# A change to a kernel

A Trainium2 kernel in raw Bass. Each change is traced through the code before it is run; then its result is given, and at the end why.

## The inputs

From the reference program:

~~~python
kernel_name = 'mk_adaln_ffn_d2_seqx_r2_a3fd0e'
~~~

The reference program's inputs, by name, type and shape:

~~~text
x: float32 [32, 128, 2048]
itok_B_3_7: int32 [32]
itok_B_0_7: int32 [32]
itok_B_2182_4065: int32 [32]
_lenS: int32 [32]
L0_cond_A: float32 [8, 2048, 16]
L0_cond_B: float32 [8, 16, 2048]
L0_ffn_up: float32 [16, 128, 512]
L0_ffn_down: float32 [16, 512, 128]
L0_ffn_perm: int32 [2048]
L1_cond_W_sess: float32 [8, 128, 256]
L1_cond_b_sess: float32 [8, 256]
L1_cond_W2: float32 [256, 128]
L1_cond_b2: float32 [128]
L1_ffn_qweight: int32 [2048, 1536]
L1_ffn_weight_scale: float32 [2048, 1]
L1_ffn_weight_zero_point: float32 [2048, 1]
L1_ffn_bias: float32 [2048]
~~~

## The kernel

This version passes the check below. Parts that the changes do not touch are left out, as marked.

~~~python
from contextlib import ExitStack
import numpy as np
import concourse.bass as bass
from concourse import mybir
F32 = mybir.dt.float32
F32R = mybir.dt.float32r
BF16 = mybir.dt.bfloat16
F16 = mybir.dt.float16
I32 = mybir.dt.int32
I8 = mybir.dt.int8
ALU = mybir.AluOpType
ACT = mybir.ActivationFunctionType
P = 128
B, C, D = 32, 128, 2048
NA, R = 8, 16
H, M = 16, 512
NS, HID = 8, 256
NK = D // P
GB = 4
GT = GB * C
NG = B // GB
HQ = 4
NQ = H // HQ
MT = M // P
KG = 7 * R
NIT = NQ * NG
STEPS = NIT * HQ
UNROLL = 8
LAST = STEPS // UNROLL
# ... lines 30 to 35 stand in the diff
HD = D // 2
PRODUCTS = 7
SLOTS = PRODUCTS * HK
SUMS = ((1, 0, 1), (0,), (2, 3, 1), (3,), (0, 3, 0), (1, 3, 0), (0, 2, 0))
# ... lines 40 to 44 left out
RAWS = 8
QF = 4
# ... lines 47 to 51 left out
def step_loop(engine, body, tail):
    for k in range(UNROLL):
        body(0, k, k // HQ + AHEAD)
    with engine.Fori(1, (NG - AHEAD) // 2) as i:
        for k in range(UNROLL):
            body(i, k, 2 * i + (k // HQ + AHEAD))
    with engine.Fori((NG - AHEAD) // 2, LAST) as i:
# ... lines 59 to 62 left out
def stage0_order(chunk, select, weights):
    pairs = {2: (0, 1), 3: (2,), 4: (3, 4), 5: (5, 6), 6: (7,)}
    for n in range(AHEAD * HQ):
# ... lines 66 to 78 stand in the diff
        def sb(ctx, name, shape, dt):
            return ctx.enter_context(nc.sbuf_tensor(name, shape, dt))
        g_dram = nc.dram_tensor("g_parts", [H, 3, R, NA, M], BF16).ap()
        bx_dram = nc.dram_tensor("bx_parts", [NG, P, GT], BF16).ap()
        ws_dram = nc.dram_tensor("ws_parts", [NS * C + 1, 2 * HID], F32).ap()
        y_dram = nc.dram_tensor("y_rows", [NIT, P, HQ, GT], F32).ap()
        x1_dram = nc.dram_tensor("x1_rows", [NG * D, GT], F32).ap()
        tot_dram = nc.dram_tensor("y_tot", [B * P], F32).ap()
        qhalf = qw.rearrange("k (h n) -> (k h) n", h=2)
        ident_sb = sb(top, "ident_sb", [P, P], F32)
        rows_sb = sb(top, "rows_sb", [P, 2], F32)
# ... lines 90 to 103 left out
        bias_v = sb(st01, "bias_v", [P, 2, B], F32)
# ... lines 105 to 107 left out
        gw = sb(st01, "gw", [P, HQ, NA, M], BF16)
        bxw = sb(st01, "bxw", [P, 2, GT], BF16)
        xt = sb(st01, "xt", [P, 2, HQ, GT], F32)
        psum = top.enter_context(nc.psum_tensor("psum", [P, 8, 512], F32))
        s_small = sem("small_loaded")
# ... lines 113 to 119 stand in the diff
        s_xcu = sem("x_chunk_used")
        s_draw = sem("down_loaded")
        s_dpart = sem("down_part_made")
        s_gmm = sem("g_product")
        s_ghi = sem("g_high")
        s_gmid = sem("g_middle")
# ... lines 126 to 134 stand in the diff
        s_wsp = sem("w_split")
        s_wst = sem("w_stored")
        s_dhi = sem("down_high")
# ... lines 138 to 154 left out
        ad_i = sb(st0, "ad_i", [P, B], I32)
        se_i = sb(st0, "se_i", [P, B], I32)
# ... lines 157 to 174 left out
        yt = sb(st1, "y_turned", [P, HQ, P], F32)
        sx_idx = sb(st1, "step_x_idx", [P, 2, HQ], I32)
        sw_idx = sb(st1, "step_w_idx", [P, 2, GB], I32)
# ... lines 178 to 190 stand in the diff
        stc.close()
        stq = ExitStack()
        qraw = sb(stq, "qraw", [P, 3, HD], I32)
# ... lines 194 to 198 left out
        DN, TX, YP, TY = (psum[:, b, :] for b in range(4, 8))
# ... lines 200 to 205 left out
        s_seen = sem("pool_waited")
# ... lines 207 to 232 left out
        part = sb(st2, "part", [P, NB, GT], F32)
# ... lines 234 to 264 left out
        s_xz = sem("zero_part_added")
        s_act_seen = sem("scalar_waited")
# ... lines 267 to 273 stand in the diff
            if x < 0 and x >= -HK and not first:
                return 32 * pr - 16 + x + HK, 0, 2 * pr - 2, x + HK
            if 0 <= x < HK and not first:
                return 32 * pr - 8 + x, 1, 2 * pr - 1, x
            if last:
# ... lines 279 to 298 left out
        def wait_slot_used(eng, pr, x):
            p, kk = divmod(x % SLOTS, HK)
            before = x // SLOTS
            if kk < HK - 1:
                eng.wait_ge(s_yu, (HK - 1) * PRODUCTS * (pr + before) + (HK - 1) * p + kk + 1)
# ... lines 304 to 311 stand in the diff
                eng.wait_ge(s_ytail[n], 16 * UNROLL // 2)
            for par in range(2):
                eng.wait_ge(s_x1st[par], 16 * HQ * NIT // 2)
        def enter_stage1(eng):
            eng.wait_ge(s_ph1, 4)
# ... lines 317 to 323 stand in the diff
                    row = row if isinstance(row, int) else sp.snap(row)
                    wait(sp, s_xcu, 2 * (HQ * g + c) + h - 1)
                    sp.dma_start(xch[:, h, :, :],
                                 xT[bass.ds(row, KC // 2 * P), :].rearrange("(k p) t -> p k t", p=P)).then_inc(s_xc[h], 16)
            def load_up(n):
                wait(sp, s_gmm, n - 1)
                sp.dma_start(up_sb[:, n % 2, :, :].rearrange("p h m -> p (h m)"),
                             up[:, n * 2 * M:(n + 1) * 2 * M]).then_inc(s_up[n % 2], 16)
            def load_down(q, dst):
# ... lines 333 to 342 left out
            def load_bx(g, par, free, stored):
                g = g if isinstance(g, int) else sp.snap(g)
                if not (isinstance(stored, int) and stored == 0):
                    wait(sp, s_bst1, stored)
                    sp.sem_inc(s_sp_seen, 1)
                wait(sp, s_u, free)
                sp.dma_start(bxw[:, par, :],
                             bx_dram[bass.ds(g, 1), :, :].rearrange("o p m -> (o p) m")).then_inc(s_bld1[par], 16)
            for q in range(NQ):
                for hq in range(HQ):
                    h = q * HQ + hq
                    wait(sp, s_u, 2 * (STEPS // NQ * q - HQ + 1 + hq) if q else 0)
                    if h % 2 == 0:
                        sp.wait_ge(s_gst[h // 2 % 2], 48 * (h // 4 + 1))
                    for rep in range(4):
                        parts, lo, n = ((0, 2), 2 * R * rep, 2 * R) if rep < 3 else ((2, 3), 6 * R, R)
                        sp.dma_start(gw[lo:lo + n, hq, :, :].rearrange("p a m -> p (a m)"),
                                     g_dram[h, parts[0]:parts[1], :, :, :].rearrange("x r a m -> (x r) (a m)")).then_inc(s_gld[hq], 16)
                def iteration(j, par):
                    it = NG * q + 2 * j + par
                    ahead = q == 0 and not (isinstance(j, int) and j == NG // 2 - 1)
                    if ahead:
                        for c in range(1 if isinstance(it, int) and it == 0 else 0, HQ):
# ... lines 366 to 379 stand in the diff
                    iteration(j, 0)
                    iteration(j, 1)
                if q + 1 < NQ:
                    if q == 0:
                        sp.wait_ge(s_bst1, 64 * (NG - AHEAD))
                    else:
                        sp.wait_ge(s_dld, HQ * (q + 1))
                    load_down(q + 1, draw)
                iteration(NG // 2 - 1, 0)
                iteration(NG // 2 - 1, 1)
            sp.wait_ge(s_ph2, 4)
            wait_stage1_stores(sp)
            def load_raws(pr, x, first):
                p, kk = divmod(x, HK)
                for m, which in enumerate(SUMS[p][:2]):
                    n = raw_number(x) + m
                    k = kk + HK * (which % 2)
                    it = 2 * pr + which // 2 + NG * (k // HQ)
                    it = it if isinstance(it, int) else sp.snap(it)
                    if not (first and n < RAWS):
                        sp.wait_ge(s_ysp, SLOTS * pr + raw_slot(n - RAWS) + 1)
                    sp.dma_start(y_raw[n % RAWS],
                                 y_dram[bass.ds(it, 1), :, k % HQ, :].rearrange("o p t -> (o p) t")).then_inc(s_raw[n % RAWS], 16)
            def load_x1(event):
# ... lines 404 to 406 left out
                wait(sp, s_o, f - 3)
                sp.dma_start(x1r[:, n % 4, :], x1_dram[bass.ds(row, P), :]).then_inc(s_x1l[n % 4], 16)
            def load_pair(pr, first=False):
                for x in range(SLOTS):
                    load_raws(pr, x, first)
                    if first and x == 4:
                        for n in range(4):
                            sp.dma_start(tot_dram.rearrange("(b i t) -> i b t", i=4, t=B)[n, :, :],
                                         yturn[n * B:(n + 1) * B, :]).then_inc(s_yst2, 16)
                    if first and x == 10:
                        sp.wait_ge(s_yst2, 64)
                        sp.dma_start(sum_sb[:].rearrange("p g t -> p (g t)"),
                                     tot_dram.rearrange("(o t) -> o t", o=1).broadcast_to([P, B * P])).then_inc(s_sum, 16)
# ... lines 420 to 422 left out
            sp.wait_ge(s_tot, 4)
            load_pair(0, True)
            with sp.Fori(1, NP) as pr:
                load_pair(pr)
            for x in range(-4, HK):
                load_x1(final(NP, x, False, True))
            for n in range(4):
# ... lines 430 to 440 stand in the diff
                nc.gpsimd.tensor_copy(sx_idx[:, par, :], x_idx[:, bass.ds(it, 1), :].rearrange("p o h -> p (o h)")).then_inc(s_idx, 1)
                pool.wait_ge(s_idx, n)
                pool.sem_inc(s_seen, 1)
                for hq in range(HQ):
                    nc.gpsimd.indirect_dma_start(
                        xt[:, par, hq, :], None, xT[:],
                        bass.IndirectOffsetOnAxis(ap=sx_idx[:, par, hq:hq + 1], axis=0)).then_inc(s_xld[par], 16)
            def gather_w(it, par, n):
                nc.gpsimd.tensor_copy(sw_idx[:, par, :], w_idx[:, bass.ds(it, 1), :].rearrange("p o h -> p (o h)")).then_inc(s_idx, 1)
                pool.wait_ge(s_idx, n)
                pool.sem_inc(s_seen, 1)
                for b in range(GB):
                    nc.gpsimd.indirect_dma_start(
                        ws[:, par, b, :, :].rearrange("p x h -> p (x h)").bitcast(F32), None, ws_dram[:],
                        bass.IndirectOffsetOnAxis(ap=sw_idx[:, par, b:b + 1], axis=0)).then_inc(s_wld[par], 16)
            def scatter_x1(it, par, hq):
                pool.wait_ge(s_x1, HQ * it + hq + 1)
                pool.sem_inc(s_seen, 1)
                nc.gpsimd.indirect_dma_start(
                    x1_dram[:], bass.IndirectOffsetOnAxis(ap=sx_idx[:, par, hq:hq + 1], axis=0),
                    xt[:, par, hq, :], None).then_inc(s_x1st[par], 16)
            pool.sem_inc(s_ph1, 1)
# ... lines 463 to 467 left out
            def down_parts(q, hq):
                pool.wait_ge(s_draw, 16 * (q + 1))
                nc.gpsimd.tensor_copy(dwt[:, hq, 0, :, :].rearrange("p m d -> p (m d)"), draw[:, hq, :]).then_inc(s_dpart, 1)
                pool.wait_ge(s_dpart, (q - 1) * HQ + hq + 1)
                nc.gpsimd.tensor_tensor(dwt[:, hq, 1, :, :].rearrange("p m d -> p (m d)"), draw[:, hq, :],
                                        dwt[:, hq, 0, :, :].rearrange("p m d -> p (m d)").bitcast(F32),
# ... lines 474 to 484 stand in the diff
                pool.sem_inc(s_seen, 1)
                nc.gpsimd.tensor_tensor(bx_sb[:], bx_sb[:], bxp[:, 0, :], ALU.subtract).then_inc(s_bmid, 1)
                pool.wait_ge(s_bmid, 3 * g + 2)
                pool.sem_inc(s_seen, 1)
                nc.gpsimd.tensor_copy(bxp[:, 1, :], bx_sb[:]).then_inc(s_bmid, 1)
                pool.wait_ge(s_bmid, 3 * g + 3)
                pool.sem_inc(s_seen, 1)
# ... lines 492 to 502 stand in the diff
                    if quad is not None and quad + 1 < NQ:
                        down_parts(quad + 1, hq)
                if not (isinstance(it, int) and it >= NIT - 2):
                    pool.wait_ge(s_tx, HQ * (it + 1))
                    pool.wait_ge(s_x1st[par], 16 * HQ * ((it - par) // 2 + 1))
                    pool.sem_inc(s_seen, 1)
                    gather_x(it + 2, par, 2 * it + 4)
                if not (isinstance(it, int) and it == NIT - 1):
                    wait(pool, s_m1, HQ * it)
                    pool.sem_inc(s_seen, 1)
                    gather_w(it + 1, 1 - par, 2 * it + 5 if not (isinstance(it, int) and it >= NIT - 2) else 2 * NIT)
            def gather_q(r):
# ... lines 515 to 518 left out
                nc.gpsimd.indirect_dma_start(
                    qraw[:, r % 3, :], None, qhalf[:],
                    bass.IndirectOffsetOnAxis(ap=qidx[:, half, HK * upper + kk:HK * upper + kk + 1], axis=0)).then_inc(s_q[r % 3], 16)
            for q in range(NQ):
                def pair(j):
                    for par in range(2):
                        it = NG * q + 2 * j + par
                        final = isinstance(j, int) and j == NG // 2 - 1
                        iteration(it, par, q if final and par == 1 else None,
                                  it + AHEAD if q == 0 and not final else None)
                pair(0)
                with pool.Fori(1, NG // 2 - 1) as j:
                    pair(j)
                if q == NQ - 1:
                    pool.wait_ge(s_dld, H)
                    for r in range(3):
                        gather_q(r)
                pair(NG // 2 - 1)
            pool.sem_inc(s_ph2, 1)
# ... lines 538 to 543 left out
            def add_x1(event):
                f, half, g, n = event
                pool.wait_ge(s_zt, f + 1)
                pool.wait_ge(s_x1l[n % 4], 16 * ((f - n % 4) // 4 + 1) if isinstance(f, int) else 4 * f - 4 * (n % 4) + 16)
                nc.gpsimd.tensor_tensor(x1r[:, n % 4, :], x1r[:, n % 4, :], zt[:, n % 2, :], ALU.add).then_inc(s_xz, 1)
            def store_out(event):
# ... lines 550 to 553 left out
                pool.sem_inc(s_seen, 1)
                pool.dma_start(out[bass.ds(row, P), :], ob[:, n % 4, :]).then_inc(s_os[n % 4], 16)
            def pool_pair(pr, lo, hi, first=False, last=False):
                for t in range(lo, hi):
# ... lines 558 to 564 left out
                    event = final(pr, t - 1, first, last)
                    if event:
                        store_out(event)
            pool_pair(0, -4, SLOTS - 4, first=True)
            with pool.Fori(1, NP) as pr:
                pool_pair(pr, -4, SLOTS - 4)
# ... lines 571 to 577 stand in the diff
                pe.wait_ge(s_acol, g + 1)
                wait(pe, s_gsp, g - 1)
                for n in range(2):
# ... lines 581 to 608 stand in the diff
            adapters = ad_v[0:1, :, :].rearrange("p i b -> p (i b)")
            regs = [[pe.alloc_register(f"adapter{par}_{b}") for b in range(GB)] for par in range(2)]
            chosen = [None] * GB
            def load_adapters(it, par):
                for b in range(GB):
                    pe.reg_load(regs[par][b], adapters[:, bass.ds(it * GB + b, 1)])
            def hidden(i, k, part):
                u = U[(k + part) % 2]
                for m in range(2):
                    for b in range(GB):
                        col = (2 * part + m) * P
                        g_tile = gw[0:KG, k % HQ, bass.ds(chosen[b], 1), col:col + P].rearrange("p o m -> p (o m)")
                        mm = nc.tensor.matmul(u[:, m, b * C:(b + 1) * C], g_tile,
                                              bxw[0:KG, k // HQ, b * C:(b + 1) * C], start=True, stop=True)
                mm.then_inc(s_u, 1)
            def step(i, k, group):
# ... lines 625 to 627 left out
                def down_half(half):
                    j = UNROLL * dn[0] + dn[1]
                    par, hq = dn[1] // HQ, dn[1] % HQ
                    if half == 0:
                        if par == 0:
                            pe.wait_ge(s_dld, dn[0] // (NG // 2) * HQ + (hq + 1))
                        pe.wait_ge(s_gs, 2 * j + 2)
                        if not tx:
                            wait(pe, s_x1, j)
                    for m in range(half * MT // 2, (half + 1) * MT // 2):
                        for n, (w, a) in enumerate(((0, ah), (1, ah), (0, al))):
                            mm = nc.tensor.matmul(DN, dwt[:, hq, w, m, :], a[:, dn[1] % 2, m // 2, m % 2, :],
                                                  start=(m == 0 and n == 0), stop=(m == MT - 1 and n == 2))
                    if half == 1:
                        mm.then_inc(s_dn, 1)
                def turn_y():
                    v = UNROLL * ty[0] + ty[1]
                    pe.wait_ge(s_ym, v + 1)
                    if group is None:
                        wait(pe, s_ye, v + CREDIT)
                    else:
                        pe.wait_ge(s_bxa, HQ * group + k % HQ + 1)
                    for t in range(HQ):
                        mm = nc.tensor.transpose(TY[:, t * P:(t + 1) * P], ym[:, t * P:(t + 1) * P], ident_sb[:])
                    mm.then_inc(s_ty, 1)
                def mixer_hidden():
                    v = UNROLL * m1[0] + m1[1]
                    par, b = m1[1] // GB, m1[1] % GB
                    if b == 0:
                        pe.wait_ge(s_wld[par], 16 * GB * (m1[0] + 1))
                        pe.wait_ge(s_xl, v + GB)
# ... lines 659 to 664 left out
                    for x in range(2):
                        n = 0
                        for w, a in ((0, xch_), (1, xch_), (0, xcl_)):
                            mm = nc.tensor.matmul(u[:, x, :], ws[:, par, b, w, x * P:(x + 1) * P],
                                                  a[:, par, b, :], start=(n == 0), stop=(n == 2))
                            n += 1
                    mm.then_inc(s_m1, 1)
                def mixer_out():
                    v = UNROLL * m2[0] + m2[1]
# ... lines 674 to 681 stand in the diff
                            mm = nc.tensor.matmul(YP, w[:, x, :], a[:, x, :],
                                                  start=(n == 0), stop=(n == 5))
                            n += 1
                    mm.then_inc(s_m2, 1)
                if now:
                    if k % HQ == 0:
                        for b in range(GB):
                            chosen[b] = pe.snap(regs[k // HQ][b], min_val=0, max_val=NA - 1)
                        pe.wait_ge(s_bld1[k // HQ], 16 * (i + 1))
                    if k < HQ:
                        pe.wait_ge(s_gld[k], 64 * (i // (NG // 2) + 1))
                    wait(pe, s_gl, 2 * s)
                    hidden(i, k, 0)
                if tx:
                    j = UNROLL * tx[0] + tx[1]
                    pe.wait_ge(s_x1, j + 1)
                    wait(pe, s_xl, j)
                    for b in range(GB):
                        mm = nc.tensor.transpose(TX[:, b * C:(b + 1) * C],
                                                 xt[:, tx[1] // HQ, tx[1] % HQ, b * C:(b + 1) * C], ident_sb[:])
                    mm.then_inc(s_tx, 1)
# ... lines 703 to 705 left out
                    if earlier(i, k, 7):
                        pe.wait_ge(s_gl1, s - 6)
                    hidden(i, k, 1)
# ... lines 709 to 722 stand in the diff
                        mixer_hidden()
                    if m2:
                        mixer_out()
# ... lines 726 to 731 left out
            pe.sem_inc(s_m2, CREDIT)
            load_adapters(0, 0)
            step_loop(pe, step, 8)
            pe.sem_inc(s_ph2, 1)
            pe.wait_ge(s_ph2, 4)
            def dense_pair(pr):
                for p in range(PRODUCTS):
                    for kk in range(HK):
# ... lines 740 to 742 left out
                        for n in range(NB):
                            if kk == 0:
                                q, of = (p - 1, pr) if p else (PRODUCTS - 1, pr - 1)
                                if q in ACT_OUT:
                                    wait(pe, s_eva, NB * (3 * of + ACT_OUT[q]) + n + 1)
                                else:
                                    wait(pe, s_evd, NB * (4 * of + DVE_OUT[q]) + n + 1)
# ... lines 750 to 752 left out
                            mm = nc.tensor.matmul(psum[:, n, :], qf[:, x % QF, n * P:(n + 1) * P], yl[:, x % 4, :],
                                                  start=False, stop=kk == HK - 1, skip_group_check=True)
                            if kk == HK - 1:
                                mm.then_inc(s_acc, 1)
                            elif n == NB - 1:
                                mm.then_inc(s_yu, 1)
            dense_pair(0)
            with pe.Fori(1, NP) as pr:
# ... lines 761 to 767 stand in the diff
            act.dma_start(bs_sb[:].rearrange("p a b -> p (a b)"), b_sess[:]).then_inc(s_small, 16)
            act.dma_start(dense_sb[:].rearrange("p a b -> p (a b)"), dense[:]).then_inc(s_small, 16)
            act.dma_start(w2raw[:].rearrange("p a b -> p (a b)"), w2[:]).then_inc(s_small, 16)
            act.dma_start(wraw[:], w_sess[:].rearrange("(s c) h -> c s h", c=C)).then_inc(s_small, 16)
            def prepare(g):
                par = g % 2
                act.wait_ge(s_gmm, g + 1)
                wait(act, s_gst[par], 48 * (g // 2))
                nc.scalar.activation(gpart[:, par, 0, :, :], psum[:, 2 * par:2 * par + 2, :], ACT.Copy).then_inc(s_ghi, 1)
                act.wait_ge(s_gsp, g + 1)
# ... lines 778 to 786 stand in the diff
                    nc.scalar.activation(dwt[:, :, 0, :, :].rearrange("p h m d -> p h (m d)"), draw0[:],
                                         ACT.Copy).then_inc(s_dhi, 1)
                if (g, c) == (1, 1):
                    act.wait_ge(s_wsp, 1)
                    act.dma_start(ws_dram[0:NS * C, :].rearrange("(s c) h -> c s h", c=C),
# ... lines 792 to 798 stand in the diff
            stage0_order(chunk, select, prepare)
            act.wait_ge(s_wst, 32)
            for n in range(2):
                act.wait_ge(s_gst[n], 48 * (H // 4))
            act.sem_inc(s_ph1, 1)
            enter_stage1(act)
            def gelu(i, k, part):
                s = UNROLL * i + k
                wait(act, s_dn, s - 1)
                nc.scalar.activation(ah[:, k % 2, part, :, :], U[(k + part) % 2], ACT.Gelu)
                wait(act, s_gs, 2 * s - 1 + part)
                nc.scalar.activation(raw[:, part, :, :], U[(k + part) % 2], ACT.Gelu).then_inc(s_gl, 1)
            def step(i, k, group):
# ... lines 812 to 815 left out
                def copy_turned():
                    v = UNROLL * ty[0] + ty[1]
                    act.wait_ge(s_ty, v + 1)
                    if now:
                        wait(act, s_yst, 16 * v + CREDIT)
                    else:
                        act.wait_ge(s_gs, 2 * STEPS)
                        wait(act, y_sem, 16 * (k // 2))
                    nc.scalar.activation(y_buf, TY, ACT.Copy).then_inc(s_ye, 1)
                def mixer_gelu():
                    v = UNROLL * m1[0] + m1[1]
                    act.wait_ge(s_m1, v + 1)
                    wait(act, s_gs1, v)
# ... lines 829 to 833 left out
                def store_turned():
                    act.wait_ge(s_ye, UNROLL * ty[0] + ty[1] + 1 + CREDIT)
                    y_dst = y_dram[bass.ds(2 * ty[0] + ty[1] // GB, 1), :, :, ty[1] % GB * C:(ty[1] % GB + 1) * C]
                    act.dma_start(y_dst.rearrange("o p k t -> (o p) k t"), y_buf.rearrange("p (k t) -> p k t", t=C)).then_inc(y_sem, 16)
                def add_b2():
                    v = UNROLL * m2[0] + m2[1]
                    act.wait_ge(s_m2, v + 1 + CREDIT)
                    wait(act, s_ym, v)
                    nc.scalar.activation(yb[:], YP, ACT.Identity, bias=b2_sb[:, 0:1]).then_inc(s_yb, 1)
# ... lines 843 to 845 left out
                if tx:
                    j = UNROLL * tx[0] + tx[1]
                    act.wait_ge(s_tx, j + 1)
                    if tx[1] % HQ == 0:
                        wait(act, s_m1, j - HQ)
                    dst = xch_[:, tx[1] // HQ, :, tx[1] % HQ * P:(tx[1] % HQ + 1) * P]
                    nc.scalar.activation(dst, TX.rearrange("p (b t) -> p b t", b=GB), ACT.Copy).then_inc(s_xh, 1)
                if now:
                    act.wait_ge(s_u, 2 * s + 2)
                    gelu(i, k, 1)
# ... lines 856 to 863 stand in the diff
                        store_turned()
                    if m2:
# ... lines 866 to 873 left out
            act.sem_inc(s_ye, CREDIT)
            act.sem_inc(s_yst, CREDIT)
            step_loop(act, step, 8)
            act.wait_ge(s_ye, STEPS + CREDIT)
            act.sem_inc(s_ph2, 1)
            act.wait_ge(s_ph2, 4)
            wait_stage1_stores(act)
            def q_operand(pr, x, first):
# ... lines 882 to 891 left out
                nc.scalar.activation(qf[:, x % QF, :], qi[:, p, kk, :], ACT.Copy).then_inc(s_qf, 1)
# ... lines 893 to 895 left out
            def y_high(pr, x, first):
# ... lines 897 to 904 left out
                nc.scalar.activation(yh[:, x % 4, :], y_source(x), ACT.Copy).then_inc(s_yh, 1)
            def bank_out(pr, p, first):
                for n in range(NB):
                    act.wait_ge(s_acc, NB * (PRODUCTS * pr + p) + n + 1)
                    if p == 0:
                        if not first:
                            act.wait_ge(s_evd, NB * (4 * pr - 2) + n + 1)
                        dst = part
                    else:
                        if not (first and p == 1):
                            act.wait_ge(s_o, 32 * pr + n + 1 - (8 if p == 1 else 0))
                        dst = dt_
                    nc.scalar.activation(dst[:, n, :], psum[:, n, :], ACT.Copy).then_inc(s_eva, 1)
            def zero_part(event, first):
                f, half, g, n = event
                act.wait_ge(s_sum, 16)
                wait(act, s_xz, f - 1)
                act.sem_inc(s_act_seen, 1)
# ... lines 923 to 943 left out
        def _(dve):
            done = 0
            def own(instruction):
                nonlocal done
                done += 1
                instruction.then_inc(s_dv, 1)
# ... lines 950 to 952 left out
            def tables():
                dve.wait_ge(s_small, SMALL)
                dve.wait_ge(s_perm, 16)
                for g in range(NG):
                    own(v.tensor_scalar(x_idx[:, :, :].rearrange("p (q g) h -> p q g h", g=NG)[:, :, g, :],
                                        perm_sb[:].rearrange("p (q h) -> p q h", h=HQ), g * D, None, ALU.add))
                for q in range(NQ):
# ... lines 960 to 966 stand in the diff
                own(v.tensor_copy(time_f[:], tl_i[:]))
                own(v.tensor_copy(permrow_f[:], pr_i[:]))
                own(v.scalar_tensor_tensor(nzero[:], dense_sb[:, 1, :], -1.0, dense_sb[:, 0, :], ALU.mult, ALU.mult))
                for h in range(2):
                    own(v.tensor_scalar(qidx[:, h, :], perm_sb[:], 2.0, float(h), ALU.mult, ALU.add))
                own(v.tensor_scalar(pmod[:], perm_sb[:], 3, None, ALU.bitwise_and))
                own(v.memset(bias_v[:], 0.0))
# ... lines 974 to 992 left out
            def prepare(g):
                par = g % 2
                part = gpart[:, par, :, :, :]
                if g == 0:
                    dve.wait_ge(s_apg, 16 * NK)
                wait(dve, s_gmm, g)
# ... lines 999 to 1001 left out
                v.tensor_tensor(grest[:], psum[:, 2 * par:2 * par + 2, :], part[:, 0, :, :], ALU.subtract).then_inc(s_gmid, 1)
                dve.wait_ge(s_gmid, 2 * g + 1)
                v.tensor_copy(part[:, 1, :, :], grest[:]).then_inc(s_gmid, 1)
                dve.wait_ge(s_gmid, 2 * g + 2)
                v.tensor_tensor(part[:, 2, :, :], grest[:], part[:, 1, :, :], ALU.subtract).then_inc(s_gsp, 1)
# ... lines 1007 to 1028 stand in the diff
                dve.wait_ge(s_bmid, 3 * g + 2)
                v.tensor_copy(bxp[:, 1, :], bx_sb[:]).then_inc(s_bmid, 1)
                dve.wait_ge(s_bmid, 3 * g + 3)
                v.tensor_tensor(bxp[:, 2, :], bx_sb[:], bxp[:, 1, :], ALU.subtract).then_inc(s_bsp, 1)
            def chunk(g, c):
# ... lines 1034 to 1036 left out
                if (g, c) == (1, 0):
# ... lines 1038 to 1041 left out
                    dve.sem_inc(s_dld, HQ - 1)
            def select(g):
                if g == AHEAD - 1:
                    dve.wait_ge(s_wsp, 1)
# ... lines 1046 to 1051 stand in the diff
                v.tensor_tensor(al[:, par, slot, :, :], raw[:, slot, :, :],
                                ah[:, par, slot, :, :].bitcast(F32), ALU.subtract).then_inc(done_sem, 1)
            def step(i, k, group):
# ... lines 1055 to 1057 left out
                def mask():
                    v3 = UNROLL * ym_item[0] + ym_item[1]
                    dve.wait_ge(s_yb, v3 + 1)
                    wait(dve, s_ty, v3)
                    b = UNROLL * (ym_item[0] % (NG // 2)) + ym_item[1]
                    v.scalar_tensor_tensor(ym[:], permrow_f[:, bass.ds(ym_item[0] // (NG // 2) * HQ * P, HQ * P)],
                                           time_f[:, bass.ds(b, 1)], yb[:], ALU.is_lt, ALU.mult,
                                           accum_out=ysum[:, bass.ds(v3, 1)]).then_inc(s_ym, 1)
                def mixer_parts():
                    v2 = UNROLL * m2[0] + m2[1]
                    dve.wait_ge(s_gl1, v2 + 1)
                    wait(dve, s_m2, v2 + CREDIT)
# ... lines 1070 to 1081 left out
                if now:
                    dve.wait_ge(s_gl, 2 * s + 1)
                    wait(dve, s_dn, s - 1)
                    low(k % 2, 0, s_gs)
                if tx:
                    j = UNROLL * tx[0] + tx[1]
                    dve.wait_ge(s_xh, j + 1)
                    cols = slice(tx[1] % HQ * P, (tx[1] % HQ + 1) * P)
                    par = tx[1] // HQ
                    v.tensor_tensor(xcl_[:, par, :, cols], TX.rearrange("p (b t) -> p b t", b=GB),
                                    xch_[:, par, :, cols].bitcast(F32), ALU.subtract).then_inc(s_xl, 1)
# ... lines 1093 to 1097 left out
                if dn:
                    j = UNROLL * dn[0] + dn[1]
                    par, hq = dn[1] // HQ, dn[1] % HQ
                    dve.wait_ge(s_dn, j + 1)
                    dve.wait_ge(s_xld[par], 16 * HQ * (dn[0] + 1))
                    v.tensor_tensor(xt[:, par, hq, :], xt[:, par, hq, :], DN, ALU.add).then_inc(s_x1, 1)
# ... lines 1104 to 1109 left out
            dve.sem_inc(s_ph2, 1)
            n_tot = 0
            ys = ysum[:].rearrange("p (q b) -> p q b", b=B)
            for a, b in ((ys[:, 0, :], ys[:, 1, :]), (ytot[:], ys[:, 2, :]), (ytot[:], ys[:, 3, :])):
                v.tensor_tensor(ytot[:], a, b, ALU.add).then_inc(s_tot, 1)
# ... lines 1115 to 1125 left out
            def q_make(x):
# ... lines 1127 to 1132 left out
                v.tensor_tensor(qi[:, to, kk, :], qi[:, a, kk, :], qi[:, b, kk, :],
                                ALU.subtract if minus else ALU.add).then_inc(s_qm, 1)
            def y_sum(pr, x, first):
# ... lines 1136 to 1141 left out
                v.tensor_tensor(tb[:, x % 2, :], y_raw[n % RAWS], y_raw[(n + 1) % RAWS],
                                ALU.subtract if SUMS[p][2] else ALU.add).then_inc(s_tb, 1)
            def y_low(pr, x):
                p = x % SLOTS // HK
                dve.wait_ge(s_yh, SLOTS * pr + x + 1)
                src = tb[:, x % 2, :] if len(SUMS[p]) > 2 else y_raw[raw_number(x) % RAWS]
                v.tensor_tensor(yl[:, x % 4, :], src, yh[:, x % 4, :].bitcast(F32), ALU.subtract).then_inc(s_ysp, 1)
# ... lines 1149 to 1173 left out
            def out_row(pr, x, event):
# ... lines 1175 to 1180 left out
                wait(dve, s_os[n % 4], (f - n % 4) * 4)
                nn = NB * half + n
                v.scalar_tensor_tensor(ob[:, n % 4, :], dt_[:, n, :], dense_sb[:, 0, nn:nn + 1], x1r[:, n % 4, :],
                                       ALU.mult, ALU.add).then_inc(s_o, 1)
# ... lines 1185 to 1209 left out
def kernel(x, itok_B_3_7, itok_B_0_7, itok_B_2182_4065, _lenS, L0_cond_A, L0_cond_B, L0_ffn_up, L0_ffn_down,
# ... lines 1211 to 1214 left out
    def spread(a):
        a = np.asarray(a)
        return np.ascontiguousarray(np.broadcast_to(a[None, :], (P, a.shape[0])))
    def columns(a):
        return np.asarray(a).reshape(NK, P).T
    k = np.arange(D)
    word = 3 * (k // 4) + np.array([0, 0, 1, 2])[k % 4]
    p = np.arange(P)
# ... lines 1223 to 1229 stand in the diff
        "b_sess": np.asarray(L1_cond_b_sess).reshape(NS, 2, P).transpose(2, 1, 0).reshape(P, 2 * NS),
        "w2": np.asarray(L1_cond_W2).reshape(2, P, P).transpose(1, 0, 2).reshape(P, 2 * P),
        "b2": np.asarray(L1_cond_b2).reshape(P, 1),
        "qw": np.asarray(L1_ffn_qweight).T[word],
        "dense": np.stack([columns(L1_ffn_weight_scale), columns(L1_ffn_weight_zero_point),
                           columns(L1_ffn_bias)], axis=1).reshape(P, 3 * NK),
        "perm": columns(L0_ffn_perm),
        "perm_row": spread(L0_ffn_perm),
        "adapter": spread(itok_B_3_7),
        "session": spread(itok_B_0_7),
# ... lines 1240 to 1246 stand in the diff
    nc = bacc.Bacc("TRN2", target_bir_lowering=False, num_devices=1)
    args = {name: nc.dram_tensor(name, a.shape, mybir.dt.from_np(a.dtype), kind="ExternalInput").ap()
            for name, a in arrays.items()}
    out = nc.dram_tensor("out", [NG * D, GT], F32, kind="ExternalOutput").ap()
    build(nc, **args, out=out)
    result = run_bass_kernel_spmd(nc, [arrays], core_ids=[0]).results[0]["out"]
    return result.reshape(NG, D, GT).transpose(0, 2, 1).reshape(B, C, D)
~~~

## The check

Each version is built for the chip and then run in the instruction-level simulator with its race detector on. The run must end, and the outputs must be finite and agree with the reference within bounds. A version can fail by a data race, a semaphore race, a deadlock, NaN or inf, wrong values, a read of memory that it has not written, or a refusal by the build. The simulator fills memory that was never written with NaN and refuses most reads of bytes that still belong to an earlier tile.

## Change 1, to the kernel above

~~~diff
--- before.py
+++ after.py
@@ -30,6 +30,7 @@
 AHEAD = 2
 KC = NK // HQ
 CREDIT = 1
+BXS = 16 * 2 * GB
 NP = NG // 2
 NB = 8
 HK = NK // 2
@@ -66,13 +67,13 @@
         chunk(n // HQ, n % HQ)
         for pair in pairs.get(n, ()):
             weights(pair)
-        if n % HQ == HQ - 1:
+        if select and n % HQ == HQ - 1:
             select(n // HQ)
 def wait(engine, sem, count):
     if not (isinstance(count, int) and count <= 0):
         engine.wait_ge(sem, count)
 def build(nc, xT, adown, bdown, up, down, w_sess, b_sess, w2, b2, qw, dense, perm, perm_row,
-          adapter, session, chan_len, time_len, ident, expand, rows, out):
+          adapter, session, chan_len, time_len, ident, rows, out):
     with ExitStack() as top:
         def sem(name):
             return top.enter_context(nc.semaphore(name))
@@ -113,7 +114,9 @@
         s_tab = sem("tables_ready")
         s_perm = sem("perm_loaded")
         s_up = [sem(f"up_loaded{n}") for n in range(2)]
-        s_bld = sem("b_loaded")
+        s_bid = sem("adapter_ids_loaded")
+        s_bix = sem("b_idx_ready")
+        s_bld = [sem(f"b_rows_loaded{n}") for n in range(2)]
         s_apg = sem("a_rows_loaded")
         s_acol = sem("a_tiles_picked")
         s_xc = [sem(f"x_chunk_loaded{c}") for c in range(2)]
@@ -126,9 +129,6 @@
         s_gsp = sem("g_split")
         s_gst = [sem(f"g_stored{n}") for n in range(2)]
         s_bxa = sem("bx_chunk_added")
-        s_bxe = sem("bx_copied")
-        s_sel = sem("select_ready")
-        s_bxs = sem("bx_selected")
         s_bsp = sem("bx_split")
         s_bst = sem("bx_stored")
         s_bst1 = sem("later_bx_stored")
@@ -178,13 +178,12 @@
         std = ExitStack()
         dwt = sb(std, "dwt", [P, HQ, 2, MT, P], F32R)
         stb = ExitStack()
-        bcol = sb(stb, "bcol", [P, NK, P], F32)
+        bsel = sb(stb, "b_selected", [P, 2, GB, NK, 2 * R], F32)
         xch = sb(stb, "xch", [P, 2, KC // 2, GT], F32)
-        bx_sb = sb(stb, "bx_sb", [P, GT], F32)
-        bxp = sb(stb, "bxp", [P, 3, GT], BF16)
-        sel = sb(stb, "sel", [P, GB, P], F32)
-        expand_sb = sb(stb, "expand_sb", [P, P], F32)
-        amask = sb(stb, "amask", [P, B], F32)
+        bx_sb = sb(stb, "bx_sb", [P, C], F32)
+        bxp = sb(stb, "bxp", [P, 3, C], BF16)
+        b_idx = sb(stb, "b_idx", [P, B], I32)
+        sb_idx = sb(stb, "step_b_idx", [P, GB], I32)
         stb.close()
         stc = ExitStack()
         draw = sb(stc, "draw", [P, HQ, MT * P], F32)
@@ -267,7 +266,7 @@
         s_o = sem("out_ready")
         s_os = [sem(f"out_stored{n}") for n in range(4)]
         block = top.enter_context(nc.Block())
-        SMALL = 16 * 13
+        SMALL = 16 * 10
         def valid(x, first, last):
             return not (first and x < 0) and not (last and x >= 0)
         def final(pr, x, first, last):
@@ -304,8 +303,11 @@
             else:
                 eng.wait_ge(s_acc, NB * PRODUCTS * (pr + before) + NB * (p + 1))
         def store_first_bx(eng, g):
-            for lo, part in ((0, 0), (32, 1), (64, 2), (96, 0)):
-                eng.dma_start(bx_dram[g, lo:lo + 32, :], bxp[lo:lo + 32, part, :]).then_inc(s_bst, 16)
+            for b in range(GB):
+                rows_b, cols = slice(32 * b, 32 * b + 32), slice(b * C, (b + 1) * C)
+                eng.dma_start(bx_dram[g, 0:96, cols].rearrange("(x r) t -> r x t", x=3),
+                              bxp[rows_b, :, :]).then_inc(s_bst, 16)
+                eng.dma_start(bx_dram[g, 96:128, cols], bxp[rows_b, 0, :]).then_inc(s_bst, 16)
         def wait_stage1_stores(eng):
             eng.wait_ge(s_yst, 16 * (STEPS - UNROLL) + CREDIT)
             for n in range(2):
@@ -317,7 +319,6 @@
         @block.sync
         def _(sp):
             sp.dma_start(perm_sb[:], perm[:]).then_inc(s_perm, 16)
-            sp.dma_start(bcol[:], bdown.rearrange("(k p) r -> p k r", p=P)).then_inc(s_bld, 16)
             def load_chunk(g, c):
                 for h in range(2):
                     row = g * D + (c * KC + h * (KC // 2)) * P
@@ -366,14 +367,14 @@
                             load_chunk(it + AHEAD, c)
                     if not (isinstance(j, int) and it == NIT - 1):
                         last = isinstance(j, int) and j == NG // 2 - 1 and par == 1
-                        load_bx((2 * j + par + 1) % NG, 1 - par, 2 * HQ * it, 0 if q or last else 64 * it)
+                        load_bx((2 * j + par + 1) % NG, 1 - par, 2 * HQ * it, 0 if q or last else BXS * it)
                 if q == 0:
                     load_chunk(AHEAD, 0)
-                    sp.wait_ge(s_bst, 64)
+                    sp.wait_ge(s_bst, BXS)
                     load_bx(0, 0, 0, 0)
                     sp.wait_ge(s_bsp, AHEAD)
                     store_first_bx(sp, AHEAD - 1)
-                    sp.wait_ge(s_bst, 64 * AHEAD)
+                    sp.wait_ge(s_bst, BXS * AHEAD)
                 iteration(0, 0)
                 iteration(0, 1)
                 with sp.Fori(1, NG // 2 - 1) as j:
@@ -430,11 +431,29 @@
                 sp.wait_ge(s_os[n], 16 * NG * NK // 4)
         @block.gpsimd
         def _(pool):
+            def gather_b(g, par):
+                if isinstance(g, int) and g < AHEAD:
+                    idx = b_idx[:, g * GB:(g + 1) * GB]
+                else:
+                    pool.wait_ge(s_xcu, 2 * HQ * (g - 1))
+                    pool.wait_ge(s_bld[1 - par], 16 * GB * ((g + 1 - par) // 2))
+                    pool.sem_inc(s_seen, 1)
+                    nc.gpsimd.tensor_copy(sb_idx[:], b_idx[:, bass.ds(g * GB, GB)]).then_inc(s_bix, 1)
+                    pool.wait_ge(s_bix, g)
+                    pool.sem_inc(s_seen, 1)
+                    idx = sb_idx[:]
+                for b in range(GB):
+                    nc.gpsimd.indirect_dma_start(
+                        bsel[:, par, b, :, :].rearrange("p k r -> p (k r)"), None, bdown[:],
+                        bass.IndirectOffsetOnAxis(ap=idx[:, b:b + 1], axis=0)).then_inc(s_bld[par], 16)
+            pool.wait_ge(s_bix, 1)
+            gather_b(0, 0)
             pool.wait_ge(s_perm, 16)
             for k in range(NK):
                 nc.gpsimd.indirect_dma_start(
                     arow[:, k, :], None, adown[:],
                     bass.IndirectOffsetOnAxis(ap=perm_sb[:, k:k + 1], axis=0)).then_inc(s_apg, 16)
+            gather_b(1, 1)
             pool.wait_ge(s_apg, 16 * NK)
             pool.wait_ge(s_tab, 1)
             def gather_x(it, par, n):
@@ -474,11 +493,11 @@
                                         ALU.subtract).then_inc(s_dld, 1)
             def later_bx(g):
                 if isinstance(g, int) and g == AHEAD:
-                    pool.wait_ge(s_bst, 64 * AHEAD)
+                    pool.wait_ge(s_bst, BXS * AHEAD)
                 else:
-                    pool.wait_ge(s_bst1, 64 * (g - AHEAD))
+                    pool.wait_ge(s_bst1, BXS * (g - AHEAD))
                     pool.sem_inc(s_seen, 1)
-                pool.wait_ge(s_bxe, g + 1)
+                pool.wait_ge(s_bxa, HQ * (g + 1))
                 pool.sem_inc(s_seen, 1)
                 nc.gpsimd.tensor_copy(bxp[:, 0, :], bx_sb[:]).then_inc(s_bmid, 1)
                 pool.wait_ge(s_bmid, 3 * g + 1)
@@ -492,11 +511,16 @@
                 nc.gpsimd.tensor_tensor(bxp[:, 2, :], bx_sb[:], bxp[:, 1, :], ALU.subtract).then_inc(s_bsp, 1)
                 pool.wait_ge(s_bsp, g + 1)
                 pool.sem_inc(s_seen, 1)
-                for lo, part in ((0, 0), (32, 1), (64, 2), (96, 0)):
-                    pool.dma_start(bx_dram[bass.ds(g, 1), lo:lo + 32, :].rearrange("o p t -> (o p) t"),
-                                   bxp[lo:lo + 32, part, :]).then_inc(s_bst1, 16)
+                for b in range(GB):
+                    rows_b, cols = slice(32 * b, 32 * b + 32), slice(b * C, (b + 1) * C)
+                    pool.dma_start(bx_dram[bass.ds(g, 1), 0:96, cols].rearrange("o (x r) t -> (o r) x t", x=3),
+                                   bxp[rows_b, :, :]).then_inc(s_bst1, 16)
+                    pool.dma_start(bx_dram[bass.ds(g, 1), 96:128, cols].rearrange("o r t -> (o r) t"),
+                                   bxp[rows_b, 0, :]).then_inc(s_bst1, 16)
             def iteration(it, par, quad, group):
                 for hq in range(HQ):
+                    if hq == 1 and group is not None:
+                        gather_b(group, par)
                     if hq == HQ - 1 and group is not None:
                         later_bx(group)
                     scatter_x1(it, par, hq)
@@ -571,7 +595,6 @@
             pool_pair(NP, -4, HK + 1, last=True)
         @block.tensor
         def _(pe):
-            pe.wait_ge(s_bld, 16)
             def weights(g):
                 par = g % 2
                 pe.wait_ge(s_up[par], 16 * (g // 2 + 1))
@@ -581,28 +604,25 @@
                     mm = nc.tensor.matmul(psum[:, 2 * par + n, :], acol[:, par, n, :], up_sb[:, par, n, :],
                                           start=True, stop=True)
                 mm.then_inc(s_gmm, 1)
-            def bx_chunk(g, c):
+            def bx_chunk(g, c, par):
                 n = HQ * g + c
                 wait(pe, s_bxa, n)
+                if c == 0:
+                    pe.wait_ge(s_bld[par], 16 * GB * ((g - par) // 2 + 1))
                 for k in range(KC):
                     h = k // (KC // 2)
                     if k % (KC // 2) == 0:
                         pe.wait_ge(s_xc[h], 16 * (n + 1))
-                    mm = nc.tensor.matmul(TY, bcol[:, c * KC + k, :], xch[:, h, k % (KC // 2), :],
-                                          start=(k == 0), stop=(k == KC - 1))
+                    for b in range(GB):
+                        mm = nc.tensor.matmul(TY[32 * b:32 * b + 32, 0:C],
+                                              bsel[:, par, b, c * KC + k, :],
+                                              xch[:, h, k % (KC // 2), b * C:(b + 1) * C],
+                                              start=(k == 0), stop=(k == KC - 1))
                     if k % (KC // 2) == KC // 2 - 1:
                         mm.then_inc(s_xcu, 1)
-            def bx_select(g):
-                pe.wait_ge(s_bxa, HQ * (g + 1))
-                pe.wait_ge(s_sel, g + 1)
-                if isinstance(g, int) and g < AHEAD:
-                    wait(pe, s_bxe, g)
-                for b in range(GB):
-                    mm = nc.tensor.matmul(YP[:, b * C:(b + 1) * C], sel[:, b, :],
-                                          bx_sb[:, b * C:(b + 1) * C], start=True, stop=True)
-                mm.then_inc(s_bxs, 1)
-            stage0_order(bx_chunk, bx_select, weights)
-            pe.wait_ge(s_bxe, AHEAD)
+            def stage0_chunk(g, c):
+                bx_chunk(g, c, g % 2)
+            stage0_order(stage0_chunk, None, weights)
             pe.wait_ge(s_gsp, H // 2)
             pe.sem_inc(s_ph1, 1)
             pe.wait_ge(s_tab, 1)
@@ -674,8 +694,6 @@
                     pe.wait_ge(s_gs1, v + 1)
                     if not (ty and now):
                         wait(pe, s_yb, v)
-                    if group is not None and k % HQ == HQ - 1:
-                        pe.wait_ge(s_bxe, group + 1)
                     n = 0
                     for x in range(2):
                         for w, a in ((w2h, mh), (w2l, mh), (w2h, ml)):
@@ -709,14 +727,12 @@
                 if group is not None:
                     if ty:
                         wait(pe, s_ye, UNROLL * ty[0] + ty[1] + CREDIT)
-                    bx_chunk(group, k % HQ)
+                    bx_chunk(group, k % HQ, (k // HQ + AHEAD) % 2)
                 if dn:
                     down_half(1)
                 if now:
                     if ty:
                         turn_y()
-                    if group is not None and k % HQ == HQ - 1:
-                        bx_select(group)
                     if k % HQ == HQ // 2:
                         load_adapters(2 * i + (k // HQ + 1), 1 - k // HQ)
                     if m1:
@@ -761,7 +777,9 @@
                 dense_pair(pr)
         @block.scalar
         def _(act):
-            for dst, src in ((ad_i, adapter), (rows_sb, rows), (expand_sb, expand), (se_i, session),
+            for dst, src in ((ad_i, adapter), (rows_sb, rows)):
+                act.dma_start(dst[:], src[:]).then_inc(s_bid, 16)
+            for dst, src in ((se_i, session),
                              (cl_i, chan_len), (tl_i, time_len), (ident_sb, ident), (b2_sb, b2)):
                 act.dma_start(dst[:], src[:]).then_inc(s_small, 16)
             act.dma_start(pr_i[:], perm_row[:]).then_inc(s_small, 16)
@@ -778,9 +796,6 @@
                 for part in range(3):
                     act.dma_start(g_dram[2 * g:2 * g + 2, part, :, :, :].rearrange("h r a m -> (r a) h m"),
                                   gpart[:, par, part, :, :]).then_inc(s_gst[par], 16)
-            def bx_copy(g):
-                act.wait_ge(s_bxs, g + 1)
-                nc.scalar.activation(bx_sb[:], YP, ACT.Copy).then_inc(s_bxe, 1)
             def chunk(g, c):
                 if (g, c) == (0, 1):
                     act.wait_ge(s_draw, 16)
@@ -792,7 +807,6 @@
                                   wsp[:].rearrange("p s x h -> p s (x h)").bitcast(F32)).then_inc(s_wst, 16)
                     act.dma_start(ws_dram[NS * C:NS * C + 1, :], zrow[:]).then_inc(s_wst, 16)
             def select(g):
-                bx_copy(g)
                 if g < AHEAD - 1:
                     act.wait_ge(s_bsp, g + 1)
                     store_first_bx(act, g)
@@ -856,8 +870,6 @@
                 if now:
                     if ty:
                         copy_turned()
-                    if group is not None and k % HQ == HQ - 1:
-                        bx_copy(group)
                     if m1:
                         mixer_gelu()
                     if ty:
@@ -960,7 +972,6 @@
                     own(v.tensor_copy(ad_v[:, q * NG:(q + 1) * NG, :].rearrange("p g b -> p (g b)"), ad_i[:]))
                 own(v.tensor_copy(ad_v[:, NIT, :], ad_i[:, 0:GB]))
                 own(v.tensor_scalar(w_row[:, 0, :], se_i[:], C, rows_sb[:, 0:1], ALU.mult, ALU.add))
-                own(v.tensor_scalar(amask[:], ad_i[:], rows_sb[:, 1:2], None, ALU.is_equal))
                 own(v.tensor_scalar(cmask[:], cl_i[:], rows_sb[:, 0:1], None, ALU.is_gt))
                 own(v.memset(zrow[:], 0.0))
                 own(v.tensor_copy(wsp[:, :, 0, :], wraw[:]))
@@ -1007,22 +1018,17 @@
                 dve.wait_ge(s_gsp, g + 1)
             def bx_add(g, c):
                 n = HQ * g + c
-                if c == HQ - 1:
-                    wait(dve, s_bxs, g)
-                    for b in range(GB):
-                        a = v.tensor_scalar(sel[:, b, :], expand_sb[:], amask[:, bass.ds(g * GB + b, 1)], None, ALU.mult)
-                    a.then_inc(s_sel, 1)
                 if c == 0:
                     wait(dve, s_bsp, g)
                     dve.wait_ge(s_xcu, 2 * n + 2)
-                    v.tensor_copy(bx_sb[:], TY).then_inc(s_bxa, 1)
+                    v.tensor_copy(bx_sb[:], TY[:, 0:C]).then_inc(s_bxa, 1)
                 else:
                     dve.wait_ge(s_bxa, n)
                     dve.wait_ge(s_xcu, 2 * n + 2)
-                    v.tensor_tensor(bx_sb[:], bx_sb[:], TY, ALU.add).then_inc(s_bxa, 1)
+                    v.tensor_tensor(bx_sb[:], bx_sb[:], TY[:, 0:C], ALU.add).then_inc(s_bxa, 1)
             def bx_parts(g):
-                dve.wait_ge(s_bxe, g + 1)
-                wait(dve, s_bst, 64 * g)
+                dve.wait_ge(s_bxa, HQ * (g + 1))
+                wait(dve, s_bst, BXS * g)
                 v.tensor_copy(bxp[:, 0, :], bx_sb[:]).then_inc(s_bmid, 1)
                 dve.wait_ge(s_bmid, 3 * g + 1)
                 v.tensor_tensor(bx_sb[:], bx_sb[:], bxp[:, 0, :], ALU.subtract).then_inc(s_bmid, 1)
@@ -1046,6 +1052,8 @@
                     dve.wait_ge(s_dld, HQ)
                     dve.sem_inc(s_ph1, 1)
                 bx_parts(g)
+            dve.wait_ge(s_bid, 32)
+            v.tensor_scalar(b_idx[:], ad_i[:], P, rows_sb[:, 0:1], ALU.mult, ALU.add).then_inc(s_bix, 1)
             stage0_order(chunk, select, prepare)
             enter_stage1(dve)
             def low(par, slot, done_sem):
@@ -1223,7 +1231,7 @@
     arrays = {
         "xT": np.asarray(x).reshape(NG, GT, D).transpose(0, 2, 1).reshape(NG * D, GT),
         "adown": np.asarray(L0_cond_A).transpose(1, 2, 0).reshape(D, R * NA),
-        "bdown": np.asarray(L0_cond_B).transpose(2, 1, 0).reshape(D, R * NA),
+        "bdown": np.asarray(L0_cond_B).reshape(NA, 1, R, NK, P).repeat(2, 1).transpose(0, 4, 3, 1, 2).reshape(NA * P, NK * 2 * R),
         "up": np.asarray(L0_ffn_up).transpose(1, 0, 2).reshape(P, H * M),
         "down": np.asarray(L0_ffn_down).reshape(H, MT, P, P).transpose(2, 0, 1, 3).reshape(P, H * MT * P),
         "w_sess": np.asarray(L1_cond_W_sess).reshape(NS * C, HID),
@@ -1240,7 +1248,6 @@
         "chan_len": spread(_lenS),
         "time_len": spread(itok_B_2182_4065),
         "ident": np.eye(P, dtype=np.float32),
-        "expand": (p[:, None] // NA == p[None, :] % R).astype(np.float32),
         "rows": np.stack([p, p % NA], axis=1).astype(np.float32),
     }
     arrays = {name: np.ascontiguousarray(a) for name, a in arrays.items()}
~~~

### Trace

1. The diff in order, as facts.
- Constant `BXS = 16*2*GB = 128` is added; stage 0 may skip `select`; the `expand` argument is dropped.
- `s_bld` becomes a pair; `s_bid` and `s_bix` are new; `s_bxe`, `s_sel` and `s_bxs` go.
- SBUF: `bcol` becomes `bsel` [P,2,GB,NK,32]. `bx_sb` and `bxp` shrink to C columns. `sel`, `expand_sb` and `amask` go. `b_idx` and `sb_idx` arrive.
- `SMALL` becomes 160. The bx stores are 8 per group. SP's bx waits scale by `BXS`.
- Pool: `gather_b`, called for groups 0 and 1 up front and for later groups at `hq == 1`. `later_bx` waits on `s_bxa`.
- PE: four matmuls per k into quadrants of `TY[:, 0:C]` (bank 7), a wait on `s_bld[par]` at c=0, and no `bx_select`.
- ACT: `bx_copy` removed; adapter and rows loads move to `s_bid`.
- DVE: `amask` and `sel` removed; `b_idx` made; adds and splits narrowed. Host: `bdown` is [1024, 512].

2. Small counts. The remaining `s_small` loads are se, cl, tl, ident, b2, pr, bs, dense, w2 and w: 10, so 160 agrees. The `s_bid` loads are two, and DVE waits 32 before reading `ad_i` and `rows_sb`. Indices are adapter*128+p, below 1024 and exact in fp32. Each row is 16*32 = 512 floats, which matches `bsel[:, par, b]`. Closed.

3. Space and overlap. Old stb without `xch`: 8192+2048+3072+2048+512+128 = 16000 bytes. New: 16384+512+768+128+16 = 17808. Growth is 1808 bytes; the total cannot be formed because allocations are left out. `draw` (4*512*4 = 8192 bytes) reuses the base of stb, hence exactly `bsel` parity 0.

4. Could `load_down(1, draw)` overwrite live `bsel`? Its line `sp.wait_ge(s_bst1, 64 * (NG - AHEAD))` is unchanged, so it waits 384 where the full total is now 6*128 = 768. SP has already run it=5, whose `load_bx` waits `BXS * it` = 640, meaning groups 2 to 6 are stored. Group 6 was the last on parity 0. Group 7 reads parity 1, bytes 8192 to 16383, outside `draw`. The weak constant is covered by the 640 wait.

5. PSUM legality. Each matmul writes `TY[32*b:32*b+32, 0:C]` with start at k=0, four groups open in one bank. The Trainium skill's PSUM page says that `first_mm` clears bits per bank and 32-partition quadrant, and that groups in different quadrants are independent. The output starts 0, 32, 64 and 96 are valid column tiles, and all four share one row tile. The inc sits on the b=3 matmul; matmuls complete in program order according to the TensorE page. DVE reads after `s_xcu`, and `wait(pe, s_bxa, n)` guards reuse. Fine.

6. Stage 0 gathers. Pool waits `s_bix` 1, then gathers group 0, raising `s_bld[0]` to 64, then group 1, raising `s_bld[1]` to 64. PE in `bx_chunk(0,0,0)` waits 64*((0-0)//2+1) = 64; for g=1, par=1 it waits 64. Both are met. The stores give `s_bst` 128 per group, and `bx_parts(1)` waits 128. `bx_add(1,0)` waits `s_bsp` 1. Stage 0 ends.

7. Is `sb_idx` overwritten while a gather still reads it? For g=3, par=1, `s_bld[1 - par]` is waited at 64*((3+1-1)//2) = 64, while group 2 ends at 128. The wait itself is too small. However, between the two gathers pool runs `later_bx(2)`, which waits `s_bxa` 12; that follows PE's wait of 128 on `s_bld[0]`. So the gather would have landed. The reuse of `bsel[par]` is guarded by `s_xcu` at 8*(g-1), all chunks through g-2. Neither is a race.

8. When does group 2's gather get issued, against when PE needs it? In pool `iteration(0, 0, None, 2)`:
- hq=0: `scatter_x1(0,0,0)` runs `pool.wait_ge(s_x1, HQ * it + hq + 1)` = 1.
- hq=1: only here comes `gather_b(2, 0)`.
The up-front calls cover groups 0 and 1 only.

9. PE in stage 1. `step_loop` calls `body(0, 0, 0//4 + 2)`, so group=2 at the first step. That step reaches `bx_chunk(group, k % HQ, (k // HQ + AHEAD) % 2)` = `bx_chunk(2, 0, 0)`. With c=0 it waits `s_bld[0]` at 64*((2-0)//2+1) = 128. The semaphore stands at 64 after group 0. The missing 64 can come only from `gather_b(2, 0)`, as parity 0 has no other gather before it.

10. Who raises `s_x1` to 1? DVE does, with `v.tensor_tensor(xt..., DN, ALU.add).then_inc(s_x1, 1)`, after `dve.wait_ge(s_dn, j + 1)` = 1. `s_dn` is incremented in `down_half(1)` (`if half == 1: mm.then_inc(s_dn, 1)`). In PE's step, `if dn: down_half(1)` stands after the `bx_chunk` call. Whatever lag the left-out line gives `dn`, even zero, item 0's second half comes after `bx_chunk(2, 0)` in PE's program. The printed credits raise `s_m2`, `s_ye` and `s_yst`, not `s_dn` or `s_x1`.

11. The cycle: PE waits for `s_bld[0]` 128; pool, which must issue that gather, waits for `s_x1` 1; DVE waits for `s_dn` 1; PE would give it only past its blocked wait. MATMULs stay in program order and the wait is PE's own, so nothing slips around it. Before the change the corresponding chunk read the preloaded `bcol` and `xch`, loaded by SP without reference to `s_x1`, so no such loop existed.

12. Remaining places. Pool's `later_bx(g)` wait at 4*(g+1) sits at hq=3, after three scatters, and is reached too late to matter. The DRAM views put 96 rows as (x r) against `bxp` quadrant b, 32 partitions by 3 by 128: shapes agree, the source partition is dim 0. PE's removed waits on `s_bxe` guarded YP use by the selection, which is gone. `turn_y` keeps its `s_bxa` wait for TY.

13. Weighing. The undersized index wait and the stale 64 both close through other waits. The stage 1 cycle is met at the first step on every schedule, and stage 0 reaches it cleanly on the printed lines. The forecast is a hang with PE on `s_bld[0]`, pool on `s_x1` and DVE short of `s_dn`. A build refusal over the 1808 added bytes remains a small possibility.

Verdict before the run: it deadlocks (chance of passing: 4 in 100).

### Result

The version deadlocked.

~~~text
DeadlockException: Deadlock detected!
simulate(): machine quiescent with 12 timeline(s) still parked — deadlock:
  Core 0: PE waits for PL, PL waits for DVE, DVE waits for PE.
  The program has branches, so an instruction said to be still to come may never run.
  Core 0: PE is stuck at I-4933 (EventSemaphore, just before kernel.py:617): b_rows_loaded0 (Sem107) is 64 and must be >= 128. PL I-1762 (DMACopy, kernel.py:446) would add 16, but comes 7 instructions after I-1750, where PL is stuck; 7 more instructions would add to it.
  Core 0: PL is stuck at I-1750 (EventSemaphore, just before kernel.py:478): x1_ready (Sem153) is 0 and must be >= 1. DVE I-14505 (TensorTensor, kernel.py:1111) would add 1, but comes 6 instructions after I-14495, where DVE is stuck; 23 more instructions would add to it.
  Core 0: DVE is stuck at I-14495 (
~~~

## Trying a fix

Steps 8 to 11 found this: PE holds at `b_rows_loaded0` 64 of 128, PL at `x1_ready` 0 of 1, and DVE's line is cut. Each `gather_b` must go out an iteration earlier; the undersized `s_bld[1 - par]` count and the stale 64 are mended too.

~~~diff
--- before.py
+++ after.py
@@ -383,5 +383,5 @@
                 if q + 1 < NQ:
                     if q == 0:
-                        sp.wait_ge(s_bst1, 64 * (NG - AHEAD))
+                        sp.wait_ge(s_bst1, BXS * (NG - AHEAD))
                     else:
                         sp.wait_ge(s_dld, HQ * (q + 1))
@@ -437,5 +437,5 @@
                 else:
                     pool.wait_ge(s_xcu, 2 * HQ * (g - 1))
-                    pool.wait_ge(s_bld[1 - par], 16 * GB * ((g + 1 - par) // 2))
+                    pool.wait_ge(s_bld[1 - par], 16 * GB * ((g + par) // 2))
                     pool.sem_inc(s_seen, 1)
                     nc.gpsimd.tensor_copy(sb_idx[:], b_idx[:, bass.ds(g * GB, GB)]).then_inc(s_bix, 1)
@@ -455,4 +455,5 @@
                     bass.IndirectOffsetOnAxis(ap=perm_sb[:, k:k + 1], axis=0)).then_inc(s_apg, 16)
             gather_b(1, 1)
+            gather_b(AHEAD, 0)
             pool.wait_ge(s_apg, 16 * NK)
             pool.wait_ge(s_tab, 1)
@@ -520,6 +521,6 @@
             def iteration(it, par, quad, group):
                 for hq in range(HQ):
-                    if hq == 1 and group is not None:
-                        gather_b(group, par)
+                    if hq == 1 and group is not None and group + 1 < NG:
+                        gather_b(group + 1, 1 - par)
                     if hq == HQ - 1 and group is not None:
                         later_bx(group)
@@ -552,6 +553,10 @@
                                   it + AHEAD if q == 0 and not final else None)
                 pair(0)
-                with pool.Fori(1, NG // 2 - 1) as j:
-                    pair(j)
+                if q == 0:
+                    for j in range(1, NG // 2 - 1):
+                        pair(j)
+                else:
+                    with pool.Fori(1, NG // 2 - 1) as j:
+                        pair(j)
                 if q == NQ - 1:
                     pool.wait_ge(s_dld, H)
~~~

Group 2 is gathered once `s_xcu` is 8, in stage 0, and group g in iteration g-3, before PE needs it. Group 3 now precedes `later_bx(2)`, so the wait of 128 must guard `sb_idx`. Unrolling quad 0 keeps group 8 from being gathered. The wait of 768 is reached in iteration 5. The main risk is an unprinted `dn` lag or a race that the hang hid. Chance of passing: 80 in 100.

The patched version passed the check.

The run confirms that the cycle is gone and that no hidden race showed; it was not run on a chip. The patch cures the fault. It gives up Pool's loop in quad 0 and holds Pool's prologue until `s_xcu` 8.

Not "Each `gather_b`": groups 0 and 1 stay. Nor "must guard": `scatter_x1(0, 0, 0)` already waits past PE's 128. No run tested that hunk or the 768 one alone.

## Why change 1 failed

The rule is that a wait never passes if an increment without which its count cannot be reached needs a later instruction of the waiting engine's own program. It comes from the order of the printed lines. Before the change, `bx_chunk` read `bcol`, which SP loaded at the start, so `bx_chunk(2, 0)` needed nothing from Pool's stage 1.

A chip would hang too (not run): the semaphores form the cycle in the program, and the Trainium skill's page on debugging hangs names an unsatisfiable set of waits as a usual cause.

The trace in hindsight. Steps 8 to 10 decided it. Step 11's "DVE waits for `s_dn` 1" holds as a dependency but is likely not the parked instruction. The message puts the `s_x1` add 6 instructions after DVE's stuck one, while the printed `s_dn` wait is 2 before that add. An earlier DVE wait that PE feeds, likely on `s_xcu`, fits. The message settles that the build accepts the added bytes and that stage 0 finishes. Step 7's undersized wait (64 for g=3) is 128 in the patched version, and step 4's factor of 64 is `BXS` there. Step 10 allowed for the left-out `dn` lag without depending on it.

To carry over. When a preloaded operand becomes a per-group gather queued behind another stage's work, take its first consumer and follow the issuing queue's earlier waits back, checking that none needs an increment the consumer's engine makes later in its own program.
